# A change to a kernel

A Trainium2 kernel in raw Bass for eight cores. Each change is traced through the code before it is run; then its result is given, and at the end why.

## The inputs

From the reference program:

~~~python
kernel_name = 'mk_seq_postln_d1_jaxref_1024_e854fa'
def setup_inputs(seed: int = 0):
    np.random.seed(seed)
    _w = jnp.asarray
    def _L0_attn_setup():
        import jax, jax.numpy as jnp
        import numpy as np
        B, S, D = (2, 2048, 1024)
        H = 16
        HD = D // H
        def _rope_tables(seq_len, head_dim, dtype):
            pos = jnp.arange(seq_len, dtype=dtype)
            inv = jnp.power(10000.0, -2.0 * jnp.arange(head_dim // 2, dtype=dtype) / head_dim)
            ang = pos[:, None] * inv[None, :]
            cos_pos = jnp.repeat(jnp.cos(ang), 2, axis=-1)
            sin_pos = jnp.repeat(jnp.sin(ang), 2, axis=-1)
            return (cos_pos, sin_pos)
        def _rotate_half_interleaved(x):
            x2 = jnp.stack([-x[..., 1::2], x[..., 0::2]], axis=-1)
            return x2.reshape(x.shape)
        key = jax.random.key(seed)
        ks = jax.random.split(key, 4)
        scale = 1.0 / np.sqrt(D)
        return {'hidden_states': jax.random.normal(ks[0], (B, S, D), jnp.float32), 'Wq': jax.random.normal(ks[1], (D, D), jnp.float32) * scale, 'bq': jnp.zeros((D,), jnp.float32), 'Wk': jax.random.normal(ks[2], (D, D), jnp.float32) * scale, 'bk': jnp.zeros((D,), jnp.float32), 'Wv': jax.random.normal(ks[3], (D, D), jnp.float32) * scale, 'bv': jnp.zeros((D,), jnp.float32)}
    _L0_attn_in = _L0_attn_setup()
    def _L0_ffn_setup():
        import jax, jax.numpy as jnp
        import numpy as np
        DIM = 1024
        def _reference_tuple_inner(x, W_r, W_k, W_v, mu_r, mu_k):
            B, T, C = x.shape
            x_prev = jnp.concatenate([jnp.zeros((B, 1, C), x.dtype), x[:, :-1, :]], axis=1)
            xr = mu_r * x + (1.0 - mu_r) * x_prev
            xk = mu_k * x + (1.0 - mu_k) * x_prev
            r = jax.nn.sigmoid(jnp.einsum('btc,dc->btd', xr, W_r))
            k = jnp.einsum('btc,dc->btd', xk, W_k)
            k_act = jnp.square(jax.nn.relu(k))
            out = r * jnp.einsum('btc,dc->btd', k_act, W_v)
            new_state = x[:, -1, :]
            return (out, new_state)
        key = jax.random.key(seed)
        ks = jax.random.split(key, 6)
        B, T, C = (8, 2048, DIM)
        x = jax.random.normal(ks[0], (B, T, C), dtype=jnp.float32)
        s = 1.0 / np.sqrt(C)
        W_r = jax.random.uniform(ks[1], (C, C), jnp.float32, -s, s)
        W_k = jax.random.uniform(ks[2], (C, C), jnp.float32, -s, s)
        W_v = jax.random.uniform(ks[3], (C, C), jnp.float32, -s, s)
        mu_r = jax.random.uniform(ks[4], (C,), jnp.float32)
        mu_k = jax.random.uniform(ks[5], (C,), jnp.float32)
        return {'x': x, 'W_r': W_r, 'W_k': W_k, 'W_v': W_v, 'mu_r': mu_r, 'mu_k': mu_k}
    _L0_ffn_in = _L0_ffn_setup()
    _d = {
        "L0_attn_hidden_states": _L0_attn_in["hidden_states"],
        "L0_attn_Wq": _L0_attn_in["Wq"],
        "L0_attn_bq": _L0_attn_in["bq"],
        "L0_attn_Wk": _L0_attn_in["Wk"],
        "L0_attn_bk": _L0_attn_in["bk"],
        "L0_attn_Wv": _L0_attn_in["Wv"],
        "L0_attn_bv": _L0_attn_in["bv"],
        "L0_ffn_W_r": _L0_ffn_in["W_r"],
        "L0_ffn_W_k": _L0_ffn_in["W_k"],
        "L0_ffn_W_v": _L0_ffn_in["W_v"],
        "L0_ffn_mu_r": _L0_ffn_in["mu_r"],
        "L0_ffn_mu_k": _L0_ffn_in["mu_k"],
    }
    _x0 = _d["L0_attn_hidden_states"]
    _d["L0_attn_hidden_states"] = jax.random.normal(jax.random.fold_in(jax.random.key(seed), 1), (2, 8192, 1024), dtype=_x0.dtype)
    del _x0
    return _d
~~~

## The kernel

This version passes the check below. Parts that the changes do not touch are left out, as marked.

~~~python
# ... lines 1 to 3 stand in the diff
import concourse.bass as bass
import concourse.mybir as mybir
from concourse.bass_utils import run_bass_kernel_spmd
F32 = mybir.dt.float32
BF16 = mybir.dt.bfloat16
AF = mybir.ActivationFunctionType
ALU = mybir.AluOpType
AX = mybir.AxisListType
BF = ml_dtypes.bfloat16
NCORE = 8
SWAP = [i ^ 1 for i in range(32)]
class Cfg:
    def __init__(self, S=8192, OWN=2048):
# ... lines 17 to 19 left out
        self.NCC = 8
        self.HP = 8
        self.FRAME = OWN + 1
        self.NSUB = OWN // 128 + 1
# ... lines 24 to 29 stand in the diff
    u = 0
    while u < nunit:
        n = 2 - u % 5 if u % 5 < 2 else 5 - u % 5
        n = min(n, (u // per_hp + 1) * per_hp - u)
        out.append((u, n))
        u += n
    return out
LAG = 5
# ... lines 38 to 54 stand in the diff
    if hp == cfg.HP - 1:
        sums.append((gaps[-1] + 4, 2 * cfg.NQT))
    plan = {}
    done = 0
    t = 0
# ... lines 60 to 68 stand in the diff
            t += 1
            continue
        for part in range(use[2]):
# ... lines 72 to 75 left out
        if use[0] == "G1":
# ... lines 77 to 79 left out
    assert not (stream or boundary or sums), (hp, stream, boundary, sums)
    return plan
def build_program(cfg):
    nc = bass.Bass("TRN2", target_bir_lowering=False)
    S, D, HP, NCC = cfg.S, cfg.D, cfg.HP, cfg.NCC
    OWN, FRAME = cfg.OWN, cfg.FRAME
    KT, KC, NSUB, NQT = cfg.KT, cfg.KC, cfg.NSUB, cfg.NQT
    di = lambda n, sh, dt=F32: nc.dram_tensor(n, sh, dt, kind="ExternalInput").ap()
    x_own_d = di("x_own", [FRAME, D])
    x_t_d = di("x_t", [KT, 128, NCC * 512])
    wq_d = di("wq", [D, D]); wk_d = di("wk", [D, D]); wv_d = di("wv", [D, D])
    wrt_d = di("wrt", [D, D]); wk2t_d = di("wk2t", [D, D]); wv2t_d = di("wv2t", [D, D])
    bq_d = di("bq_t", [128, HP]); bk_d = di("bk_t", [128, HP])
    bv_d = di("bv_b", [128, D])
    mur_d = di("mur_t", [128, NCC]); muk_d = di("muk_t", [128, NCC])
    cs_d = di("cs", [KT, 128, 1024], BF16)
# ... lines 96 to 101 left out
    xT_sp = nc.dram_tensor("xT_spill", [KT, 128, NCC * 512], BF16).ap()
# ... lines 103 to 105 left out
    def sem(n):
        return es.enter_context(nc.semaphore(n))
# ... lines 108 to 116 left out
    sel_sb = sbt(es, "sel_sb", [128, KT, 32], BF16)
# ... lines 118 to 125 left out
    wv_sb = [sbt(esw, f"wv_sb{i}", [128, NCC * 512], BF16) for i in range(2)]
    xb = [sbt(esw, f"xb{i}", [128, NCC * 512], BF16) for i in range(3)]
# ... lines 128 to 139 left out
    wk_sb = [sbt(esq, f"wk_sb{i}", [128, NCC * 128], BF16) for i in range(2)]
    wq_sb = [sbt(esq, f"wq_sb{i}", [128, NCC * 128], BF16) for i in range(2)]
    bvb_sb = sbt(esq, "bvb_sb", [128, D], F32)
    cs_sb = [sbt(esq, f"cs_sb{i}", [128, 1024], BF16) for i in range(2)]
    kpre = [sbt(esq, f"kpre{i}", [128, 512], BF16) for i in range(2)]
# ... lines 145 to 149 left out
    ksq = [sbt(esq, f"ksq{i}", [128, 512], BF16) for i in range(4)]
    qsq = [sbt(esq, f"qsq{i}", [128, 512], BF16) for i in range(4)]
    qbsq = sbt(esq, "qbsq", [128, 1], BF16)
# ... lines 153 to 158 left out
    psa_v = [pst(esa, f"psa_v{i}", [128, 512]) for i in range(4)]
    psa_n = pst(esa, "psa_n", [128, 512])
# ... lines 161 to 168 left out
    a_cast = sem("a_cast")
# ... lines 170 to 172 left out
    a_vfull = sem("a_vfull")
    a_vfree = sem("a_vfree")
# ... lines 175 to 177 left out
    a_qsq = sem("a_qsq")
    a_nfull = sem("a_nfull")
    a_nfree = sem("a_nfree")
    a_msq = sem("a_msq")
    a_root = sem("a_root")
    a_mneg = sem("a_mneg")
# ... lines 184 to 189 stand in the diff
        KQ.append(("K", kt))
        if kt < NQT:
            KQ.append(("Q", kt))
    KQ.append(("QB", 0))
    def rope(dve, pre, n, kind, cs, out):
        w = 1 if kind == "QB" else 512
        o = 511 if kind == "QB" else 0
# ... lines 197 to 209 left out
    def add_q(dve, b, qt):
        for h in range(2):
            for half in range(2):
                r = dve.tensor_tensor(
                    qd[b][h][half * 64:half * 64 + 64, qt * 512:(qt + 1) * 512],
# ... lines 215 to 236 left out
    with nc.Block("phA") as blkA:
        @blkA.sync
        def _(sp):
            for dst, src in ((bq_sb, bq_d), (bk_sb, bk_d), (mur_sb, mur_d), (muk_sb, muk_d),
                             (ident32_sb, ident32_d), (sel_sb, sel_d), (ones_sb, ones_d),
                             (maskprev_sb, maskprev_d), (epsv_sb, epsv_d)):
                sp.dma_start(out=dst[tuple([slice(None)] * len(src.shape))],
                             in_=src).then_inc(a_const, 16)
            def load(kt):
                for e in range(2):
                    n = 2 * kt + e
                    if n >= 4:
                        sp.wait_ge(a_cast, n - 3)
                    sp.dma_start(out=xf[n % 4][:, :], in_=x_t_d[kt, :, e * 2048:(e + 1) * 2048]
                                 ).then_inc(a_xin[n % 4], 16)
                if kt >= 2:
                    sp.wait_ge(a_rope, KQ.index(("Q" if kt - 2 < NQT else "K", kt - 2)) + 1)
                sp.dma_start(out=cs_sb[kt % 2][:, :], in_=cs_d[kt, :, :]
                             ).then_inc(a_cs[kt % 2], 16)
            load(0)
            sp.dma_start(out=bvb_sb[:, :], in_=bv_d).then_inc(a_const, 16)
# ... lines 258 to 261 left out
        def _(pool):
            pool.dma_start(out=wk_sb[0].rearrange("p (c m) -> p c m", m=128),
                           in_=wk_d[:, 0:128].rearrange("(c p) m -> p c m", p=128)
                           ).then_inc(a_wk, 16)
            pool.dma_start(out=wv_sb[0].rearrange("p (c m) -> p c m", m=512),
                           in_=wv_d[:, 0:512].rearrange("(c p) m -> p c m", p=128)
                           ).then_inc(a_wv, 16)
            pool.dma_start(out=wq_sb[0].rearrange("p (c m) -> p c m", m=128),
                           in_=wq_d[:, 0:128].rearrange("(c p) m -> p c m", p=128)
# ... lines 271 to 275 left out
            for n, (kind, kt) in enumerate(KQ):
                pool.wait_ge(a_kpre, n + 1)
                if kind == "K":
                    if kt >= 4:
                        pool.wait_ge(a_nfree, kt // 4)
                    pool.tensor_tensor(ksq[kt % 4][:, :], kpre[kt % 2][:, :], kpre[kt % 2][:, :],
                                       ALU.mult).then_inc(a_ksq, 1)
                elif kind == "Q":
                    pool.tensor_tensor(qsq[kt][:, :], qpre[kt % 2][:, :], qpre[kt % 2][:, :],
                                       ALU.mult).then_inc(a_qsq, 1)
                else:
                    pool.tensor_tensor(qbsq[:, :], qbpre[:, :], qbpre[:, :], ALU.mult
                                       ).then_inc(a_qsq, 1)
                if kind == "K" and kt % 4 == 3:
                    g = kt // 4
                    pool.wait_ge(a_vfree, 4 * (kt + 1))
                    for b in range(2):
                        pool.dma_start(out=v_sp[2 + b, :, :, g * 520:(g + 1) * 520],
                                       in_=vsa[g % 2].rearrange("p (b c m) -> p b c m", b=2, c=4)
                                       [:, b, :, :]).then_inc(a_vsp[g % 2], 16)
                if kind == "K" and kt == 6:
# ... lines 297 to 302 stand in the diff
                kind, kt = KQ[n]
                if n >= 2:
                    pe.wait_ge(a_kpre, n - 1)
                w = wk_sb[0] if kind == "K" else wq_sb[0]
                for cc in range(NCC):
                    if kind == "QB":
                        r = pe.matmul(psa_k[n % 2][:, 0:1], w[:, cc * 128:(cc + 1) * 128],
                                      xb[(KT - 1) % 3][:, cc * 512 + 511:cc * 512 + 512],
                                      start=(cc == 0), stop=(cc == NCC - 1))
                    else:
                        r = pe.matmul(psa_k[n % 2][:, :], w[:, cc * 128:(cc + 1) * 128],
                                      xb[kt % 3][:, cc * 512:(cc + 1) * 512],
                                      start=(cc == 0), stop=(cc == NCC - 1))
                r.then_inc(a_kfull, 1)
            def k_norms(g):
                pe.wait_ge(a_ksq, 4 * g + 4)
                if g > 0:
                    pe.wait_ge(a_nfree, g)
                for i in range(4):
# ... lines 322 to 363 stand in the diff
                         ).then_inc(a_nfull, 1)
            pe.wait_ge(a_mneg, 1)
            pe.matmul(psa_n[:, 0:1], ones_sb[:, :], mneg_bf[:, 0:1], start=True, stop=True
                      ).then_inc(a_nfull, 1)
        @blkA.scalar
        def _(act):
            act.wait_ge(a_const, 16 * 10)
            n = 0
            def evict():
                kind, kt = KQ[n]
                act.wait_ge(a_kfull, n + 1)
                if kind == "K" and kt >= 2:
                    act.wait_ge(a_rope, KQ.index(("K", kt - 2)) + 1)
                    act.wait_ge(a_ksq, kt - 1)
                elif kind == "Q" and kt >= 2:
                    act.wait_ge(a_rope, KQ.index(("Q", kt - 2)) + 1)
                    act.wait_ge(a_qsq, kt - 1)
                if kind == "QB":
                    act.activation(qbpre[:, :], psa_k[n % 2][:, 0:1], AF.Identity,
                                   bias=bq_sb[:, 0:1], scale=1.0).then_inc(a_kpre, 1)
                else:
                    pre, bias = ((kpre, bk_sb) if kind == "K" else (qpre, bq_sb))
                    act.activation(pre[kt % 2][:, :], psa_k[n % 2][:, :], AF.Identity,
                                   bias=bias[:, 0:1], scale=1.0).then_inc(a_kpre, 1)
            def cast(kt):
                for e in range(2):
                    m = 2 * kt + e
                    act.wait_ge(a_xin[m % 4], 16 * (m // 4 + 1))
                    if kt >= 3 and e == 0:
                        act.wait_ge(a_vfull, 4 * (kt - 2))
                        act.wait_ge(a_kfull, KQ.index(("Q" if kt - 3 < NQT else "K", kt - 3)) + 1)
                    act.copy(xb[kt % 3][:, e * 2048:(e + 1) * 2048], xf[m % 4][:, :]
                             ).then_inc(a_cast, 1)
# ... lines 397 to 410 left out
        def _(dve):
# ... lines 412 to 415 left out
            def rotate():
                kind, kt = KQ[n]
                dve.wait_ge(a_kpre, n + 1)
                if kind != "QB":
                    dve.wait_ge(a_cs[kt % 2], 16 * (kt // 2 + 1))
                pre = {"K": kpre[kt % 2], "Q": qpre[kt % 2], "QB": qbpre}[kind]
                rope(dve, pre, 0, kind, cs_sb[(KT - 1 if kind == "QB" else kt) % 2], None)
                if kind == "K":
                    add_k(dve, 0, kt).then_inc(a_rope, 1)
                elif kind == "Q":
                    add_q(dve, 0, kt).then_inc(a_rope, 1)
                else:
                    add_qb(dve, 0).then_inc(a_rope, 1)
                dve.drain()
            def v_evict(kt, c4):
                m = 4 * kt + c4
                g = kt // 4
                dve.wait_ge(a_vfull, m + 1)
                if kt % 4 == 0 and c4 == 0 and g >= 2:
                    dve.wait_ge(a_vsp[g % 2], 32 * (g // 2))
                ps = psa_v[c4].rearrange("p (b h d) -> p b h d", b=4, h=2)
                bb = bvb_sb[:, 0:512].rearrange("p (b h d) -> p b h d", b=4, h=2)
                dve.tensor_tensor(v5[:, :, c4 * 16 + kt, :, 0:64], ps[:, 0:2], bb[:, 0:2],
                                  ALU.add)
                dve.tensor_tensor(vsa5[g % 2][:, :, c4, kt % 4, :, 0:64], ps[:, 2:4], bb[:, 2:4],
                                  ALU.add).then_inc(a_vfree, 1)
# ... lines 442 to 448 stand in the diff
                        rotate()
                        n += 1
                if kt < NQT:
                    rotate()
                    n += 1
                if kt % 4 == 1 and kt > 4:
# ... lines 455 to 467 stand in the diff
            guard_negative(dve).then_inc(a_mneg, 1)
            dve.wait_ge(a_nfull, 7)
            dve.tensor_copy(mhat_sb[:, 0:1], psa_n[:, 0:1])
# ... lines 471 to 480 left out
    ps_s = pst(esb, "ps_s", [128, 5 * 512])
    ps_x = pst(esb, "ps_x", [128, 512])
# ... lines 483 to 489 stand in the diff
    b_cs = [sem(f"b_cs{i}") for i in range(2)]
    b_vin = [sem(f"b_vin{i}") for i in range(2)]
    b_vsp = [sem(f"b_vsp{i}") for i in range(2)]
    b_vst = sem("b_vst")
# ... lines 494 to 500 left out
    b_jfull = sem("b_jfull")
    b_jfree = sem("b_jfree")
    b_pre = sem("b_pre")
    b_rope = sem("b_rope")
    b_ksq = sem("b_ksq")
    b_qsq = sem("b_qsq")
# ... lines 507 to 509 left out
    b_mhat = sem("b_mhat")
# ... lines 511 to 514 left out
    UPH = NQT * 2 * KC
    NU = HP * UPH
    NSEG = HP * NQT * 2
    GROUPS = exp_groups(NU, UPH)
    GROUP_OF = [g for g, (u, k) in enumerate(GROUPS) for _ in range(k)]
    SLOTS = [[u - hp * UPH for u in range(hp * UPH, (hp + 1) * UPH) if u % 5 == 1]
             for hp in range(HP)]
# ... lines 522 to 524 left out
    def gaps(hp):
        return [0 if hp == 0 and m == 0 else
                min(t for t, u in enumerate(SLOTS[hp])
                    if GROUP_OF[hp * UPH + u] > last_values(hp * 2 * NQT + m - 1))
                for m in range(2 * NQT)]
    PLAN = [side_work(hp, cfg, SLOTS[hp], gaps(hp)) for hp in range(HP)]
    def slot_of(g):
        u = GROUPS[g][0] + GROUPS[g][1] - 1
        hp = u // UPH
        if u - hp * UPH in SLOTS[hp]:
            return hp, SLOTS[hp].index(u - hp * UPH)
        return None
    VALUES = [[] for _ in range(len(GROUPS) + 1)]
    for v in range(NU):
        seg = v // KC
        g = GROUP_OF[v + LAG] if v + LAG < NU else len(GROUPS)
# ... lines 541 to 550 stand in the diff
            kind, i, part, parts = PLAN[hp][t]
            if part == parts - 1:
# ... lines 553 to 564 stand in the diff
            return JUSE[hp, "Q", kt]
        return JUSE[hp, "V" if hp < 4 else "K", kt]
# ... lines 567 to 595 stand in the diff
                sp.dma_start(out=v4[:, hp % 2, :, :],
                             in_=v_sp[hp].rearrange("p c (k x) -> p (c k) x", x=130)
                             ).then_inc(b_vin[hp % 2], 16)
            for hp in range(HP - 1):
# ... lines 600 to 603 left out
                if hp + 1 == 4:
                    load_v(4)
# ... lines 606 to 623 stand in the diff
                pool.dma_start(out=wq_sb[hp % 2].rearrange("p (c m) -> p c m", m=128),
                               in_=wq_d[:, hp * 128:(hp + 1) * 128]
                               .rearrange("(c p) m -> p c m", p=128)).then_inc(b_w[hp % 2], 16)
            def store_ctx(m):
                hp, qt = m // NQT, m % NQT
                pool.wait_ge(b_ctxn, 2 * (m + 1))
                pool.dma_start(
                    out=ctx_sp[1 + qt * 512:1 + (qt + 1) * 512, hp * 128:(hp + 1) * 128]
# ... lines 632 to 634 left out
            def load_ffw(w_d, bufs):
                for i in range(2):
# ... lines 637 to 643 stand in the diff
                    pool.wait_ge(b_jfull, JUSE[3, "V", KT - 1])
                    load_ffw(wrt_d, wv_sb)
# ... lines 646 to 652 stand in the diff
                for t in sorted(PLAN[hp]):
# ... lines 654 to 670 stand in the diff
                        if hp > 0:
                            pool.wait_ge(b_mhat, hp)
                        pool.tensor_tensor(qsq[i][:, :], qpre[i % 2][:, :], qpre[i % 2][:, :],
                                           ALU.mult).then_inc(b_qsq, 1)
                    elif kind == "QB":
                        pre += 1
# ... lines 677 to 685 stand in the diff
                            in_=vsb[g % 2].rearrange("p (t m) -> p t m", t=4)
                        ).then_inc(b_vsp[g % 2], 16)
                    elif kind == "T":
                        seg = hp * 2 * NQT + i - 2
                        if seg % 2 == 1:
                            store_ctx(seg // 2)
                    elif kind == "BP":
# ... lines 693 to 698 left out
            store_ctx(HP * NQT - 1)
        @blkB.tensor
        def _(pe):
            def scores(u):
                hp, seg, w = u // UPH, u // KC, u % KC
                qt, h = (seg // 2) % NQT, seg % 2
# ... lines 705 to 707 left out
                pe.matmul(ps_s[:, bank * 512:(bank + 1) * 512],
                          kd[hp % 2][h][row:row + 64, (w // 2) * 128:(w // 2 + 1) * 128],
                          qd[hp % 2][h][row:row + 64, qt * 512:(qt + 1) * 512],
                          start=True, stop=True).then_inc(b_qk, 1)
            def values(u, last):
# ... lines 713 to 721 left out
                for half in (1 - last, last):
# ... lines 723 to 729 left out
            juse = 0
            def take_j():
# ... lines 732 to 744 stand in the diff
                                      xt, start=st, stop=en)
                    elif kind == "Q":
                        r = pe.matmul(ps_j[:, :], wq_sb[(hp + 1) % 2][:, cc * 128:(cc + 1) * 128],
                                      xt, start=st, stop=en)
                    elif kind == "QB":
                        r = pe.matmul(ps_j[:, 0:1],
                                      wq_sb[(hp + 1) % 2][:, cc * 128:(cc + 1) * 128],
                                      xt[:, 511:512], start=st, stop=en)
                    else:
                        r = pe.matmul(ps_j[:, :], xt[:, hp * 128:(hp + 1) * 128],
                                      wv_sb[1][:, cc * 512:(cc + 1) * 512], start=st, stop=en)
# ... lines 756 to 764 left out
            def norms(hp, kind, i):
                if kind == "N":
                    pe.wait_ge(b_ksq, hp * KT + 4 * i + 4)
                    for m in range(4):
                        r = pe.matmul(ps_j[0:32, :], sel_sb[:, 4 * i + m, :], ksq[m][:, :],
                                      start=(m == 0), stop=(m == 3))
                else:
                    pe.wait_ge(b_qsq, (hp + 1) * (NQT + 1))
                    for qt in range(NQT):
                        pe.matmul(ps_j[0:32, :], sel_sb[:, qt, :], qsq[qt][:, :],
                                  start=(qt == 0), stop=False)
# ... lines 776 to 803 left out
            for g, (u, k) in enumerate(GROUPS):
                for m in range(u, u + k):
                    scores(m)
                if slot_of(g) is not None and slot_of(g)[1] in PLAN[u // UPH]:
# ... lines 808 to 823 left out
                    if part == parts - 1:
                        r.then_inc(b_jfull, 1)
# ... lines 826 to 831 left out
            ctx_transposes(NSEG - 1).then_inc(b_jfull, 1)
        @blkB.scalar
        def _(act):
            for g, (u, k) in enumerate(GROUPS):
                hp = u // UPH
                if u % UPH == 0 and hp > 0:
                    act.wait_ge(b_mhat, hp)
# ... lines 839 to 842 left out
                if hp + 1 < HP and u <= AT[hp, "G1"] + 6 < u + k:
                    act.wait_ge(b_msq, hp + 1)
                    guard_root(act).then_inc(b_root, 1)
                if u <= AT[hp, "BS"] + 2 < u + k:
                    act.wait_ge(b_jfull, JUSE[hp, "BS", 0])
# ... lines 848 to 852 left out
        def _(dve):
# ... lines 854 to 860 left out
            def normalize(seg):
# ... lines 862 to 868 left out
                    ctxn[m % 2].rearrange("p (s d) -> p s d", s=4)[:, :, h * 64:h * 64 + 64],
                    ps[:, :, 0:64], rl_sb[:, :].unsqueeze(2).to_broadcast([128, 4, 64]), ALU.mult
# ... lines 871 to 878 stand in the diff
                                      None, ALU.add).then_inc(b_jfree, 1)
# ... lines 880 to 898 stand in the diff
                        ps_j.rearrange("p (t h d) -> p t h d", t=4, h=2),
                        bvb_sb[:, 512:1024].rearrange("p (t h d) -> p t h d", t=4, h=2),
                        ALU.add).then_inc(b_jfree, 1)
                    dve.drain().then_inc(b_vst, 1)
                elif kind == "N":
                    dve.reduce_max(nrm_sb[:, i:i + 1], ps_j[0:32, :], axis=AX.X
                                   ).then_inc(b_jfree, 1)
                elif kind == "QN":
# ... lines 907 to 910 left out
                elif kind == "G1":
                    guard_products(dve, ps_j).then_inc(b_jfree, 1)
                    dve.drain().then_inc(b_msq, 1)
                elif kind == "G2":
                    dve.tensor_copy(mhat_sb[:, hp + 1:hp + 2], ps_j[:, 0:1]
                                    ).then_inc(b_jfree, 1)
                    dve.drain().then_inc(b_mhat, 1)
                elif kind == "BP":
# ... lines 919 to 926 left out
                    r.then_inc(b_jfree, 1)
                    dve.drain().then_inc(b_bnd, 1)
# ... lines 929 to 935 stand in the diff
                rope(dve, pre, 0, kind, cs_sb[n % 2], None)
            def rotated(hp, kind, i):
                add = {"K": add_k, "Q": add_q, "QB": add_qb}[kind]
                if kind == "QB":
                    add_qb(dve, (hp + 1) % 2).then_inc(b_rope, 1)
                else:
                    add(dve, (hp + 1) % 2, i).then_inc(b_rope, 1)
# ... lines 943 to 952 left out
            for g in range(len(GROUPS)):
                if slot_of(g) is not None:
                    hp, t = slot_of(g)
                    kind, i = last_part(hp, t - 2)
                    if kind in ("K", "Q", "QB"):
                        rotated(hp, kind, i)
                    elif kind == "G1":
# ... lines 960 to 962 left out
                    if kind in ("K", "Q", "QB"):
                        products(hp, kind, i)
                    kind, i = last_part(hp, t)
                    if kind is not None:
                        juse += 1
                        if kind != "BS":
                            dve.wait_ge(b_jfull, juse)
# ... lines 970 to 974 left out
            dve.wait_ge(b_jfull, juse + 1)
# ... lines 976 to 1020 left out
    NT = NQT
    def block(s):
        return xbd[0:1, :] if s == 0 else x1n[(s - 1) % 12][:, :]
    with nc.Block("phC") as blkC:
        @blkC.sync
        def _(sp):
            for i in range(2):
                sp.wait_ge(b_csp[i], 16 * HP * NQT // 2)
            sp.wait_ge(b_bout, 32 * HP)
            def load(s):
                if s >= 2:
                    sp.wait_ge(c_add, s - 1)
                row, n = (0, 1) if s == 0 else (1 + (s - 1) * 128, 128)
                if s > 12:
                    m = s - 13
                    sp.wait_ge(c_out[m % 4], 16 * (m // 4 + 1))
                sp.dma_start(out=xo[s % 2][0:n, :], in_=x_own_d[row:row + n, :]
                             ).then_inc(c_xo[s % 2], 16)
                sp.dma_start(out=block(s), in_=ctx_sp[row:row + n, :]).then_inc(c_cg[s % 2], 16)
            def store(m):
                sp.wait_ge(c_y, m + 1)
# ... lines 1042 to 1051 left out
            for i in range(4):
                sp.wait_ge(c_out[i], 16 * NT)
        @blkC.tensor
        def _(pe):
# ... lines 1056 to 1115 left out
        def _(act):
# ... lines 1117 to 1181 left out
        def _(pool):
# ... lines 1183 to 1220 left out
        def _(dve):
# ... lines 1222 to 1280 left out
def _host_constants(cfg):
    S, HD = cfg.S, 64
# ... lines 1283 to 1293 left out
def make_in_maps(cfg, x, Wq, bq, Wk, bk, Wv, bv, W_r, W_k2, W_v2, mu_r, mu_k,
                 ncores=NCORE):
    cos, sin, ident32, sel, ones_row = _host_constants(cfg)
    HP = cfg.HP
# ... lines 1298 to 1334 left out
def kernel(L0_attn_hidden_states, L0_attn_Wq, L0_attn_bq, L0_attn_Wk,
           L0_attn_bk, L0_attn_Wv, L0_attn_bv, L0_ffn_W_r, L0_ffn_W_k,
           L0_ffn_W_v, L0_ffn_mu_r, L0_ffn_mu_k):
    cfg = Cfg()
# ... lines 1339 to 1354 left out
~~~

## The check

Each version is built for the chip and then run in the instruction-level simulator with its race detector on. The run must end, and the outputs must be finite and agree with the reference within bounds. A version can fail by a data race, a semaphore race, a deadlock, NaN or inf, wrong values, a read of memory that it has not written, or a refusal by the build. The simulator fills memory that was never written with NaN and refuses most reads of bytes that still belong to an earlier tile.

## Change 1, to the kernel above

~~~diff
--- before.py
+++ after.py
@@ -1,3 +1,4 @@
+import itertools
 import numpy as np
 import ml_dtypes
 from contextlib import ExitStack
@@ -24,6 +25,8 @@
         self.KT = S // 512
         self.KC = S // 128
         self.NQT = OWN // 512
+        first = [self.KT - 3, self.KT - 2, self.KT - 1, self.KT - 4] + list(range(self.KT - 4))
+        self.ORDER = [first] + [list(range(self.KT)) for _ in range(self.HP - 2)]
         self.DT = [(o, min(512, self.FRAME - o)) for o in range(1, self.FRAME, 512)]
 def exp_groups(nunit, per_hp):
     out = []
@@ -38,17 +41,18 @@
 def side_work(hp, cfg, slots, gaps):
     stream = []
     if hp + 1 < cfg.HP:
-        for kt in range(cfg.KT):
+        for p, kt in enumerate(cfg.ORDER[hp]):
             stream.append(("K", kt, 2))
             if hp < 4:
                 stream.append(("V", kt, 2))
             if kt < cfg.NQT:
                 stream.append(("Q", kt, 2))
-            if kt % 4 == 1 and kt > 4:
-                stream.append(("N", kt // 4 - 1, 1))
-        stream += [("QB", 0, 1), ("N", cfg.KT // 4 - 1, 1), ("QN", 0, 1), ("G1", 0, 1)]
+            if kt == cfg.KT - 1:
+                stream.append(("QB", 0, 1))
+            if p % 4 == 1 and p > 4:
+                stream.append(("N", p // 4 - 1, 1))
+        stream += [("N", cfg.KT // 4 - 1, 1), ("QN", 0, 1), ("G1", 0, 1)]
     total = sum(n for _, _, n in stream)
-    first = 5 if hp == 0 else 0
     last = len(slots) - 9
     boundary = [("BS", 0, 4), ("BP", 0, 4)]
     sums = [(gaps[m], m) for m in range(2 * cfg.NQT) if hp > 0 or m > 1]
@@ -60,9 +64,9 @@
     while t < len(slots):
         if sums and t >= sums[0][0]:
             use = ("T", sums.pop(0)[1], 1)
-        elif boundary and t >= ((0, 5) if hp == 0 else (30, 38))[2 - len(boundary)]:
+        elif boundary and t >= (30, 38)[2 - len(boundary)]:
             use = boundary.pop(0)
-        elif stream and t >= first and done * (last - first) <= (t - first) * total:
+        elif stream and done * last <= t * total:
             use = stream.pop(0)
             done += use[2]
         else:
@@ -184,6 +188,7 @@
     a_ones = sem("a_ones")
     a_vsp = [sem(f"a_vsp{i}") for i in range(2)]
     a_qz = sem("a_qz")
+    b_w = [sem(f"b_w{i}") for i in range(2)]
     CONST_N = 11
     KQ = []
     for kt in range(KT):
@@ -297,6 +302,10 @@
                     pool.dma_start(out=wv_sb[1].rearrange("p (c m) -> p c m", m=512),
                                    in_=wv_d[:, 512:1024].rearrange("(c p) m -> p c m", p=128)
                                    ).then_inc(a_wv1, 16)
+                    for dst, src in ((wk_sb, wk_d), (wq_sb, wq_d)):
+                        pool.dma_start(out=dst[1].rearrange("p (c m) -> p c m", m=128),
+                                       in_=src[:, 128:256].rearrange("(c p) m -> p c m", p=128)
+                                       ).then_inc(b_w[1], 16)
         @blkA.tensor
         def _(pe):
             def kq_proj(n):
@@ -322,42 +331,52 @@
                     r = pe.matmul(psa_n[0:32, :], sel_sb[:, 4 * g + i, :], ksq[i][:, :],
                                   start=(i == 0), stop=(i == 3))
                 r.then_inc(a_nfull, 1)
+            def v_proj(kt, c4):
+                m = 4 * kt + c4
+                if m >= 4:
+                    pe.wait_ge(a_vfree, m - 3)
+                for cc in range(NCC):
+                    r = pe.matmul(psa_v[c4][:, :],
+                                  xb[kt % 3][:, cc * 512 + c4 * 128:cc * 512 + c4 * 128 + 128],
+                                  wv_sb[0][:, cc * 512:(cc + 1) * 512],
+                                  start=(cc == 0), stop=(cc == NCC - 1))
+                r.then_inc(a_vfull, 1)
+            def q_norms():
+                pe.wait_ge(a_qsq, NQT + 1)
+                pe.wait_ge(a_nfree, 4)
+                for qt in range(NQT):
+                    pe.matmul(psa_n[0:32, :], sel_sb[:, qt, :], qsq[qt][:, :],
+                              start=(qt == 0), stop=False)
+                pe.matmul(psa_n[0:32, 0:1], sel_sb[:, NQT, :], qbsq[:, :], start=False, stop=True
+                          ).then_inc(a_nfull, 1)
             pe.wait_ge(a_const, 16 * 10)
             pe.wait_ge(a_wk, 16)
             n = 0
-            for kt in range(KT):
+            for kt in range(KT - 1):
                 pe.wait_ge(a_cast, 2 * (kt + 1))
                 kq_proj(n)
                 n += 1
                 if kt == 0:
                     pe.wait_ge(a_wv, 16)
                 for c4 in range(4):
-                    m = 4 * kt + c4
-                    if m >= 4:
-                        pe.wait_ge(a_vfree, m - 3)
-                    for cc in range(NCC):
-                        r = pe.matmul(psa_v[c4][:, :],
-                                      xb[kt % 3][:, cc * 512 + c4 * 128:cc * 512 + c4 * 128 + 128],
-                                      wv_sb[0][:, cc * 512:(cc + 1) * 512],
-                                      start=(cc == 0), stop=(cc == NCC - 1))
-                    r.then_inc(a_vfull, 1)
+                    v_proj(kt, c4)
                 if kt < NQT:
                     if kt == 0:
                         pe.wait_ge(a_wq, 16)
                     kq_proj(n)
                     n += 1
-                if kt == KT - 1:
-                    kq_proj(n)
                 if kt % 4 == 1 and kt > 4:
                     k_norms(kt // 4 - 1)
+            kt = KT - 1
+            pe.wait_ge(a_cast, 2 * (kt + 1))
+            kq_proj(n)
+            kq_proj(n + 1)
+            v_proj(kt, 0)
+            v_proj(kt, 1)
             k_norms(3)
-            pe.wait_ge(a_qsq, NQT + 1)
-            pe.wait_ge(a_nfree, 4)
-            for qt in range(NQT):
-                pe.matmul(psa_n[0:32, :], sel_sb[:, qt, :], qsq[qt][:, :],
-                          start=(qt == 0), stop=False)
-            pe.matmul(psa_n[0:32, 0:1], sel_sb[:, NQT, :], qbsq[:, :], start=False, stop=True
-                      ).then_inc(a_nfull, 1)
+            v_proj(kt, 2)
+            q_norms()
+            v_proj(kt, 3)
             pe.wait_ge(a_nfree, 5)
             pe.transpose(psa_n[0:1, 0:32], nrm_sb[:, 5:6], ident32_sb[0:32, 0:32])
             pe.transpose(psa_n[0:1, 32:64], nrm_sb[:, 4:5], ident32_sb[0:32, 0:32]
@@ -442,7 +461,7 @@
             def norm_max(i):
                 dve.wait_ge(a_nfull, i + 1)
                 dve.reduce_max(nrm_sb[:, i:i + 1], psa_n[0:32, :], axis=AX.X)
-            for kt in range(KT):
+            for kt in range(KT - 1):
                 for c4 in range(4):
                     v_evict(kt, c4)
                     if c4 == 1:
@@ -455,13 +474,20 @@
                     dve.wait_ge(a_nfull, kt // 4)
                     dve.reduce_max(nrm_sb[:, kt // 4 - 1:kt // 4], psa_n[0:32, :], axis=AX.X
                                    ).then_inc(a_nfree, 1)
+            kt = KT - 1
+            v_evict(kt, 0)
             rotate()
+            n += 1
+            v_evict(kt, 1)
             dve.wait_ge(a_nfull, 4)
             dve.reduce_max(nrm_sb[:, 3:4], psa_n[0:32, :], axis=AX.X)
             dve.drain()
             dve.reduce_max(nrm_sb[:, 5:6], nrm_sb[:, 0:4], axis=AX.X).then_inc(a_nfree, 1)
+            v_evict(kt, 2)
             dve.wait_ge(a_nfull, 5)
             dve.reduce_max(nrm_sb[:, 4:5], psa_n[0:32, :], axis=AX.X).then_inc(a_nfree, 1)
+            rotate()
+            v_evict(kt, 3)
             dve.wait_ge(a_nfull, 6)
             guard_products(dve, psa_n).then_inc(a_msq, 1)
             dve.wait_ge(a_root, 1)
@@ -483,7 +509,6 @@
     ps_y = pst(esb, "ps_y", [128, 512])
     ps_j = pst(esb, "ps_j", [128, 512])
     vsb5 = [v.rearrange("p (b k h d) -> p b k h d", b=4, k=4, h=2) for v in vsb]
-    b_w = [sem(f"b_w{i}") for i in range(2)]
     b_xin = [sem(f"b_xin{i}") for i in range(3)]
     b_xin0 = [sem(f"b_xin0{i}") for i in range(3)]
     b_spill = [sem(f"b_spill{i}") for i in range(3)]
@@ -541,10 +566,16 @@
         VALUES[max(g, last_values(seg - 1) + 2) if seg > 0 else g].append(v)
     def v_at(c):
         return (c % 4) * 16 + c // 4
-    def tiles_rotated(n):
-        return sum(1 + (m % KT < NQT) + (m % KT == KT - 1) for m in range(n + 1))
+    def x_tile(n):
+        return cfg.ORDER[n // KT][n % KT]
+    def place(hp, kt):
+        return hp * KT + cfg.ORDER[hp].index(kt)
+    def x_buf(n):
+        return (n + 1) % 3
     JUSE = {}
     AT = {}
+    ROTATED = [0] * ((HP - 1) * KT)
+    QSQ = {}
     uses = 0
     for hp in range(HP):
         for t in sorted(PLAN[hp]):
@@ -553,12 +584,22 @@
                 uses += 1
                 JUSE[hp, kind, i] = uses
                 AT[hp, kind] = hp * UPH + SLOTS[hp][t]
+                if kind in ("K", "Q", "QB"):
+                    ROTATED[place(hp, KT - 1 if kind == "QB" else i)] += 1
+                if kind in ("Q", "QB"):
+                    QSQ[hp, kind, i] = len(QSQ) + 1
+    ROTATED = list(itertools.accumulate(ROTATED))
+    def projected(hp):
+        return max(JUSE[hp, kind, i] for p, kind, i in JUSE
+                   if p == hp and kind in ("K", "Q", "QB"))
     def x_landed(n):
-        first = 0 if n < KT else KT
-        return ((b_xin0 if n < KT else b_xin)[n % 3],
+        first = 3 if n < KT else KT
+        return ((b_xin0 if n < KT else b_xin)[x_buf(n)],
                 16 * sum(m % 3 == n % 3 for m in range(first, n + 1)))
+    def spilled(n):
+        return b_spill[x_buf(n)], 16 * (n // 3 + 1)
     def tile_used(n):
-        hp, kt = n // KT, n % KT
+        hp, kt = n // KT, x_tile(n)
         if kt == KT - 1:
             return JUSE[hp, "QB", 0]
         if kt < NQT:
@@ -567,29 +608,30 @@
     with nc.Block("phB") as blkB:
         @blkB.sync
         def _(sp):
-            for i in range(2):
-                sp.wait_ge(a_vsp[i], 64)
-            NT = (HP - 1) * KT
             def load(n):
                 if n >= KT:
                     sp.wait_ge(b_jfull, tile_used(n - 3))
                     if n < KT + 3:
-                        sp.wait_ge(b_spill[n % 3], 16 * ((n - 3) // 3 + 1))
+                        sp.wait_ge(*spilled(n - 3))
                     if n < 2 * KT:
-                        sp.wait_ge(b_spill[n % KT % 3], 16 * (n % KT // 3 + 1))
-                    sp.dma_start(out=xb[n % 3][:, :], in_=xT_sp[n % KT, :, :]
-                                 ).then_inc(b_xin[n % 3], 16)
+                        sp.wait_ge(*spilled(place(0, x_tile(n))))
+                    sp.dma_start(out=xb[x_buf(n)][:, :], in_=xT_sp[x_tile(n), :, :]
+                                 ).then_inc(b_xin[x_buf(n)], 16)
                 if n >= 2:
-                    sp.wait_ge(b_rope, tiles_rotated(n - 2))
-                sp.dma_start(out=cs_sb[n % 2][:, :], in_=cs_d[n % KT, :, :]
+                    sp.wait_ge(b_rope, ROTATED[n - 2])
+                sp.dma_start(out=cs_sb[n % 2][:, :], in_=cs_d[x_tile(n), :, :]
                              ).then_inc(b_cs[n % 2], 16)
                 if n < KT:
-                    sp.wait_ge(*x_landed(n))
-                    sp.dma_start(out=xT_sp[n, :, :], in_=xb[n % 3][:, :]
-                                 ).then_inc(b_spill[n % 3], 16)
+                    if n >= 3:
+                        sp.wait_ge(*x_landed(n))
+                    sp.dma_start(out=xT_sp[x_tile(n), :, :], in_=xb[x_buf(n)][:, :]
+                                 ).then_inc(b_spill[x_buf(n)], 16)
             def load_v(hp):
                 sp.wait_ge(b_ctx, 2 * (hp - 1) * 2 * NQT)
                 sp.wait_ge(b_bnd, hp - 1)
+                if hp == 2:
+                    for i in range(2):
+                        sp.wait_ge(a_vsp[i], 64)
                 if hp >= 4:
                     for i in range(2):
                         sp.wait_ge(b_vsp[i], 16 * 2 * 4)
@@ -606,18 +648,15 @@
         @blkB.gpsimd
         def _(pool):
             def load_x(n):
-                if n >= 3:
-                    pool.wait_ge(b_jfull, tile_used(n - 3))
-                    pool.wait_ge(b_spill[n % 3], 16 * (n // 3))
-                pool.dma_start(out=xb[n % 3][:, :], in_=x_t_d[n, :, :]).then_inc(b_xin0[n % 3], 16)
-            for n in range(3):
-                load_x(n)
+                pool.wait_ge(b_jfull, tile_used(n - 3))
+                pool.wait_ge(*spilled(n - 3))
+                pool.dma_start(out=xb[x_buf(n)][:, :], in_=x_t_d[x_tile(n), :, :]
+                               ).then_inc(b_xin0[x_buf(n)], 16)
             for b in range(2):
                 pool.memset(vsb5[b][:, :, :, :, 64:65], 1.0).then_inc(b_ones, 1)
             def load_w(hp):
-                if hp >= 2:
-                    if hp > 2:
-                        pool.wait_ge(b_jfull, JUSE[hp - 3, "QB", 0])
+                if hp > 2:
+                    pool.wait_ge(b_jfull, projected(hp - 3))
                 pool.dma_start(out=wk_sb[hp % 2].rearrange("p (c m) -> p c m", m=128),
                                in_=wk_d[:, hp * 128:(hp + 1) * 128]
                                .rearrange("(c p) m -> p c m", p=128)).then_inc(b_w[hp % 2], 16)
@@ -637,7 +676,6 @@
                     pool.dma_start(out=bufs[i][:, 0:4 * D].rearrange("p (c m) -> p c m", m=D),
                                    in_=w_d[i * 512:(i + 1) * 512, :]
                                    .rearrange("(c p) m -> p c m", p=128)).then_inc(b_ffw, 16)
-            load_w(1)
             pre = 0
             for hp in range(HP):
                 if hp == 5:
@@ -646,7 +684,7 @@
                 elif hp == 6:
                     load_ffw(wv2t_d, wv2_sb)
                 elif hp == 7:
-                    pool.wait_ge(b_jfull, JUSE[6, "QB", 0])
+                    pool.wait_ge(b_jfull, projected(6))
                     load_ffw(wk2t_d, xb)
                 if 1 <= hp < HP - 1:
                     load_w(hp + 1)
@@ -654,17 +692,18 @@
                     kind, i, part, parts = PLAN[hp][t]
                     if part < parts - 1:
                         continue
-                    n = hp * KT + i
                     if kind == "K":
+                        n = place(hp, i)
+                        p = n % KT
+                        if 3 <= n + 2 < KT:
+                            load_x(n + 2)
                         pre += 1
                         pool.wait_ge(b_pre, pre)
                         if n >= 4:
-                            pool.wait_ge(b_mhat, hp) if i < 4 else pool.wait_ge(
-                                b_jfull, JUSE[hp, "N", i // 4 - 1])
-                        pool.tensor_tensor(ksq[i % 4][:, :], kpre[n % 2][:, :],
+                            pool.wait_ge(b_mhat, hp) if p < 4 else pool.wait_ge(
+                                b_jfull, JUSE[hp, "N", p // 4 - 1])
+                        pool.tensor_tensor(ksq[p % 4][:, :], kpre[n % 2][:, :],
                                            kpre[n % 2][:, :], ALU.mult).then_inc(b_ksq, 1)
-                        if 3 <= n + 2 < KT:
-                            load_x(n + 2)
                     elif kind == "Q":
                         pre += 1
                         pool.wait_ge(b_pre, pre)
@@ -677,9 +716,9 @@
                         pool.wait_ge(b_pre, pre)
                         pool.tensor_tensor(qbsq[:, :], qbpre[:, :], qbpre[:, :], ALU.mult
                                            ).then_inc(b_qsq, 1)
-                    elif kind == "V" and i % 4 == 3:
-                        g = hp * 4 + i // 4
-                        pool.wait_ge(b_vst, hp * KT + i + 1)
+                    elif kind == "V" and place(hp, i) % 4 == 3:
+                        g = place(hp, i) // 4
+                        pool.wait_ge(b_vst, place(hp, i) + 1)
                         pool.dma_start(
                             out=v_sp[4:8, :, hp, (i // 4) * 520:(i // 4 + 1) * 520]
                             .rearrange("t p m -> p t m"),
@@ -732,13 +771,14 @@
                 if juse > 0:
                     pe.wait_ge(b_jfree, juse)
             def project(hp, kind, kt, part, parts):
-                n = hp * KT + (KT - 1 if kind == "QB" else kt)
+                n = place(hp, KT - 1 if kind == "QB" else kt)
                 if kind == "K" and part == 0:
-                    pe.wait_ge(*x_landed(n))
-                    if kt == 0:
+                    if n >= 3:
+                        pe.wait_ge(*x_landed(n))
+                    if n % KT == 0:
                         pe.wait_ge(b_w[(hp + 1) % 2], 32 * (hp // 2 + 1))
                 for cc in range(part * NCC // parts, (part + 1) * NCC // parts):
-                    xt = xb[n % 3][:, cc * 512:(cc + 1) * 512]
+                    xt = xb[x_buf(n)][:, cc * 512:(cc + 1) * 512]
                     st, en = (cc == 0), (cc == NCC - 1)
                     if kind == "K":
                         r = pe.matmul(ps_j[:, :], wk_sb[(hp + 1) % 2][:, cc * 128:(cc + 1) * 128],
@@ -871,8 +911,8 @@
                 ).then_inc(b_jfree, 1)
                 dve.drain().then_inc(b_ctxn, 1)
             def read_bank(hp, kind, i):
-                n = hp * KT + i
                 if kind == "K":
+                    n = place(hp, i)
                     if n >= 2:
                         dve.wait_ge(b_ksq, n - 1)
                     dve.tensor_scalar(kpre[n % 2][:, :], ps_j[:, :], bk_sb[:, hp + 1:hp + 2],
@@ -880,19 +920,20 @@
                     dve.drain().then_inc(b_pre, 1)
                 elif kind == "Q":
                     if hp * NQT + i >= 2:
-                        dve.wait_ge(b_qsq, hp * (NQT + 1) + i - 1 - (i < 2))
+                        dve.wait_ge(b_qsq, QSQ[(hp, "Q", i - 2) if i >= 2 else
+                                               (hp - 1, "Q", i + NQT - 2)])
                     dve.tensor_scalar(qpre[i % 2][:, :], ps_j[:, :], bq_sb[:, hp + 1:hp + 2],
                                       None, ALU.add).then_inc(b_jfree, 1)
                     dve.drain().then_inc(b_pre, 1)
                 elif kind == "QB":
                     if hp > 0:
-                        dve.wait_ge(b_qsq, hp * (NQT + 1))
+                        dve.wait_ge(b_qsq, QSQ[hp - 1, "QB", 0])
                     dve.tensor_scalar(qbpre[:, :], ps_j[:, 0:1], bq_sb[:, hp + 1:hp + 2],
                                       None, ALU.add).then_inc(b_jfree, 1)
                     dve.drain().then_inc(b_pre, 1)
                 elif kind == "V":
-                    g = hp * 4 + i // 4
-                    if i % 4 == 0 and g >= 2:
+                    g = place(hp, i) // 4
+                    if place(hp, i) % 4 == 0 and g >= 2:
                         dve.wait_ge(b_vsp[g % 2], 16 * (g // 2))
                     dve.tensor_tensor(
                         vsb5[g % 2][:, :, i % 4, :, 0:64],
@@ -929,7 +970,7 @@
                 elif kind == "T":
                     normalize(hp * 2 * NQT + i - 2)
             def products(hp, kind, i):
-                n = hp * KT + (KT - 1 if kind == "QB" else i)
+                n = place(hp, KT - 1 if kind == "QB" else i)
                 if kind == "K":
                     dve.wait_ge(b_cs[n % 2], 16 * (n // 2 + 1))
                 pre = {"K": kpre[n % 2], "Q": qpre[i % 2], "QB": qbpre}[kind]
~~~

### Trace

1. The hunks, in order.
- `itertools` import.
- `ORDER` per head pair: `[13,14,15,12,0..11]` for hp 0, identity for hp 1 to 6.
- `side_work`: streams tiles in that order, puts `QB` right after tile 15, drops `first` and the hp 0 special boundary times.
- `b_w` is created before phase A; the phase A Pool queue fills `wk_sb[1]`, `wq_sb[1]` at kt 6, incrementing `b_w[1]`.
- Phase A PE: `v_proj` and `q_norms` become functions; tile 15 is taken out of the loop and interleaved with the norms (`psa_k`, `psa_v`, `psa_n`; `a_kfull`, `a_vfull`, `a_nfull`).
- Phase A DVE: tile 15 likewise (`a_vfree`, `a_nfree`, `a_rope`).
- Phase B: `x_tile`, `place`, `x_buf`, `ROTATED`, `QSQ`, `projected`, `spilled`; SP and Pool loads, spill, Pool products, PE projections and DVE reads indexed by them; the wait on `a_vsp` moves into `load_v(2)`.

2. Retained tiles. Phase A writes tile kt into `xb[kt % 3]`: 13 in `xb[1]`, 14 in `xb[2]`, 15 in `xb[0]`. Phase B has `x_buf(n) = (n + 1) % 3`, so n = 0, 1, 2 name buffers 1, 2, 0, and `x_tile` names 13, 14, 15. They match. n = 3 (tile 12) goes to buffer 1 after `b_jfull` reaches `tile_used(0)` and after `spilled(0)` = `b_spill[1]` at 16. `x_landed(3)` counts m = 3 only: 16 on `b_xin0[1]`, correct. `x_landed(15)` counts m = 3, 6, 9, 12, 15: 80, correct.

3. Weights. At kt 6 two DMAs each add 16 to `b_w[1]`, giving 32. PE at hp 0 waits `32 * (0 // 2 + 1)` = 32. Later `load_w(3)` brings 64, which hp 2 waits for; `load_w(2)` brings `b_w[0]` to 32, which hp 1 waits for. Phase A's `kq_proj` reads only `wk_sb[0]` and `wq_sb[0]`, so the early write has no reader there. Closed.

4. Phase A tail on PE. After kt 14 the new order is:
- wait `a_cast` 32, `kq_proj(n)` for K15, `kq_proj(n + 1)` for QB;
- `v_proj(15,0)`, `v_proj(15,1)`, `k_norms(3)`;
- `v_proj(15,2)`, `q_norms()`, `v_proj(15,3)`.

`KQ` is K0, Q0, ..., K3, Q3, K4, ..., K15, QB: 21 entries, so n is 19 for K15 and 20 for QB. Their `psa_k` halves are 1 and 0, guarded by `a_kpre` 18 and 19. For QB, `a_kpre` 19 is the eviction of entry 18 (K14), already possible. No trouble at this point.

5. DVE tail against it: `v_evict(15,0)`, `rotate()` (K15), `v_evict(15,1)`, wait `a_nfull` 4, reduce, `v_evict(15,2)`, wait `a_nfull` 5, reduce, `rotate()` (QB), `v_evict(15,3)`. The n-th order on DVE agrees with PE: `k_norms(3)` makes `a_nfull` 4, and `q_norms` makes it 5. `k_norms(3)` needs `a_ksq` 16, from Pool's K15 product, which Pool issues after `a_kpre` 20 and `a_nfree` 3. Pool reaches that product before any other wait of that trip, so `k_norms(3)` can run. Between PE and DVE alone there is no cycle.

6. Does `q_norms` have its inputs? It begins with `pe.wait_ge(a_qsq, NQT + 1)`, that is 5. The increments of `a_qsq` are on Pool: four from the Q entries and the fifth from `pool.tensor_tensor(qbsq[:, :], qbpre[:, :], qbpre[:, :], ALU.mult).then_inc(a_qsq, 1)`, in the trip n = 20. So Pool must finish its trip n = 19 first.

7. Pool's trip n = 19 is K15. After the `ksq[3]` product it meets `if kind == "K" and kt % 4 == 3:` with kt = 15, and there
`pool.wait_ge(a_vfree, 4 * (kt + 1))`, that is 64. This wait is unchanged by the diff. Pool's stream is in order, so the QB product is not issued until `a_vfree` is 64.

8. Who brings `a_vfree` to 64? `v_evict` increments it once, on its second `tensor_tensor`. Sixteen tiles of four chunks give exactly 64, and the last comes from `v_evict(15,3)`. After `v_evict(15,2)` the count is 63. An extra increment elsewhere would also break the meaning of `pe.wait_ge(a_vfree, m - 3)`, where m - 3 is exactly the count of evictions that frees `psa_v[c4]`.

9. Can `v_evict(15,3)` run? On DVE it stands after `dve.wait_ge(a_nfull, 5)`, which only `q_norms` satisfies. Independently, its own `dve.wait_ge(a_vfull, 64)` needs `v_proj(15,3)`, which PE issues after `q_norms()`. Therefore:
- PE in `q_norms` waits for `a_qsq` 5;
- Pool, before the fifth increment, waits for `a_vfree` 64;
- DVE, before the 64th increment, waits for `a_nfull` 5 and `a_vfull` 64;
- both of those come from PE at or after `q_norms`.

Is there a way out by reordering? The Trainium skill lets TensorE pull only weight loads ahead of matmuls in flight; matmuls stay in program order, so `v_proj(15,3)` cannot overtake `q_norms`. Semaphore counts do not depend on timing here, so every schedule reaches 4, 63 and 4 on `a_qsq`, `a_vfree` and `a_nfull` and stays there.

10. Does the earlier order show the same cycle? Formerly all four V chunks of tile 15 were issued in the loop, before the QB projection and the norms, and DVE evicted all four before its norm reads. `a_vfree` thus reached 64 without `a_qsq`, and Pool went on to QB. The new interleaving puts one V chunk behind the norm whose input is queued behind that chunk.

11. Remaining places, briefly. Pool's phase B `K` branch now issues `load_x(n + 2)` before the product; at n = 1 it loads tile 12 into `xb[1]`, needing `tile_used(0)` = the V use of tile 13, ahead of K of tile 14 in `("K", "V")` stream order, so no cycle is seen. `ROTATED` accumulates by place: place 2 holds K15 and QB, places 4 to 7 hold K and Q; the stream has the same order. `QSQ` numbers Q and QB in plan order, putting hp 0's QB first, as Pool issues them. The V store group `place // 4` for hp 0 places 0 to 3 holds tiles 13, 14, 15, 12, all with `i // 4` = 3, and `i % 4` still fills each slot once. The moved `a_vsp` wait, 64 per semaphore, precedes hp 2's V load; whether any early phase B buffer overlaps `vsa` is in lines left out, as is any other use of the removed SP-local `NT`.

12. Weighing. The phase B renumbering agrees with itself where it is printed. The phase A tail contains a closed wait cycle across PE, Pool and DVE, certain on every schedule and met before phase B starts. The forecast is a hang in phase A with the last V chunk of tile 15 never projected.

Verdict before the run: it deadlocks (chance of passing: 2 in 100).

### Result

The version deadlocked.

~~~text
DeadlockException: Deadlock detected!
simulate(): machine quiescent with 5 timeline(s) still parked — deadlock:
  Core 0: PE waits for PL, PL waits for DVE, DVE waits for PE.
  Core 0: PE is stuck at I-1020 (EventSemaphore, just before kernel.py:348): a_qsq (Sem120) is 4 and must be >= 5. PL I-224 (TensorTensor, kernel.py:292) would add 1, but comes 4 instructions after I-220, where PL is stuck.
  Core 0: PL is stuck at I-220 (EventSemaphore, just before kernel.py:298): a_vfree (Sem116) is 63 and must be >= 64. DVE I-1673 (TensorTensor, kernel.py:459) would add 1, but comes 15 instructions after I-1658, where DVE is stuck.
  Core 0: DVE is stuck at I-1658 (EventSemaphore, just before kernel.py:488): a_nfull (Sem121) is 4 and must be >= 5. PE I-1026 (Matmult, kernel.py:350) would add 1, but comes 6 instructions after I-1020, where PE is stuck; 2 more instructions would add to it.
  Core 0: ACT is stuck at I-1208 (EventSemaphore, just before kernel.py:239): a_msq (Sem123) is 0 and must be >= 1. DVE I-1677 (TensorTensor, kernel.py:233) would add 1, but comes 19 instructions after I-1658, where DVE is stuck.
  Core 0: SP is stuck at I-1696 (EventSemaphore, just before kernel.py:622): barrier_Pool_Activation_PE_DVE_SP_release (Sem97) is 0 and must be >= 1. PL I-1699 (EventSemaphore, just before kernel.py:656) would add 4, but comes 8 instructions after I-220, where PL is stuck; 2 more instructions would add to it.
~~~

## Trying a fix

Step 9 of the trace found this cycle. The message gives PE `a_qsq` at 4 of 5, PL `a_vfree` at 63 of 64 and DVE `a_nfull` at 4 of 5. Pool must issue the QB product before waiting for the last V chunk; moving that store keeps the new PE and DVE interleaving.

~~~diff
--- before.py
+++ after.py
@@ -292,7 +292,8 @@
                     pool.tensor_tensor(qbsq[:, :], qbpre[:, :], qbpre[:, :], ALU.mult
                                        ).then_inc(a_qsq, 1)
-                if kind == "K" and kt % 4 == 3:
-                    g = kt // 4
-                    pool.wait_ge(a_vfree, 4 * (kt + 1))
+                vt = KT - 1 if kind == "QB" else kt
+                if kind == "QB" or (kind == "K" and kt % 4 == 3 and kt < KT - 1):
+                    g = vt // 4
+                    pool.wait_ge(a_vfree, 4 * (vt + 1))
                     for b in range(2):
                         pool.dma_start(out=v_sp[2 + b, :, :, g * 520:(g + 1) * 520],
~~~

Pool now brings `a_qsq` to 5 after `a_kpre` 21, then waits for `a_vfree` 64. PE can finish `q_norms` and the last V projection, and DVE its eviction. There are still four V stores, with `g` 3 last, so each `a_vsp` still totals 64. The main risk is a race in phase B, never reached before: its renumbering and the later `a_vsp` wait touch buffers whose placement is left out. Chance of passing: 76 in 100.

The patched version passed the check.

The run confirms that the wait cycle is gone and that the phase B renumbering and the moved `a_vsp` wait pass in the simulator; the patched version was not run on a chip. The patch cures the fault. It gives up only the early issue of the last V store. "Pool must issue the QB product before waiting" holds only with the new PE and DVE order kept: projecting and evicting that chunk before the query norms also breaks the cycle.

## Why change 1 failed

The rule is that a wait on an in-order queue holds everything behind it, so no increment it needs may depend on work queued later on that same engine. It comes from the code's counts and queue order. In the starting kernel all four V chunks of tile 15 were projected and evicted before the query norms, so Pool's unedited store wait could be met first.

A chip would hang too (not run): the Trainium skill's page on hangs names unsatisfiable semaphore waits as a cause.

The trace in hindsight. Steps 6 to 9 decided it and hold: they follow the norm's input to Pool, and from Pool back to the postponed chunk.

Step 11 leaves the `vsa` overlap to left-out lines. The deadlock came before phase B, so the first run did not test it; the patched version keeps the moved `a_vsp` wait and met no objection in the simulator. The same holds for the phase B renumbering.

To carry over. When work on an in-order engine queue is moved behind a wait, follow the count that the wait needs to its producer and check every earlier wait on that producer's queue, including unedited ones, against the work just postponed.
